# A change to a kernel

A Trainium2 kernel in Tile. Each change is traced through the code before it is run; then its result is given, and at the end why.

## The inputs

The reference program's inputs, by name, type and shape:

~~~text
x: float32 [625, 512]
src: int32 [20625]
dst: int32 [20625]
edge_type_2: int32 [20625]
L0_gnn_basis1: float32 [30, 512, 512]
L0_gnn_att1: float32 [2, 30]
L0_gnn_gate_w1: float32 [2, 512, 1]
L0_gnn_root1: float32 [512, 512]
L0_gnn_bias1: float32 [512]
L0_gnn_basis2: float32 [30, 512, 512]
L0_gnn_att2: float32 [2, 30]
L0_gnn_gate_w2: float32 [2, 512, 1]
L0_gnn_root2: float32 [512, 512]
L0_gnn_bias2: float32 [512]
L0_mix_W_qkv: float32 [512, 1536]
L0_mix_W_out: float32 [512, 512]
L0_mix_b_out: float32 [512]
L0_ffn_Wr: float32 [512, 8]
L0_ffn_br: float32 [8]
L0_ffn_W1: float32 [8, 512, 512]
L0_ffn_b1: float32 [8, 512]
L0_ffn_W2: float32 [8, 512, 512]
L0_ffn_b2: float32 [8, 512]
L1_gnn_W1: float32 [512, 128]
L1_gnn_b1: float32 [128]
L1_gnn_a1s: float32 [128]
L1_gnn_a1d: float32 [128]
L1_gnn_Wsk1: float32 [512, 128]
L1_gnn_bsk1: float32 [128]
L1_gnn_g1: float32 [128]
L1_gnn_be1: float32 [128]
L1_gnn_Wh1: float32 [16, 128, 512]
L1_gnn_bh1: float32 [16, 512]
L1_gnn_Wh2: float32 [16, 512, 128]
L1_gnn_bh2: float32 [16, 128]
L1_gnn_Wsk2: float32 [128, 1024]
L1_gnn_bsk2: float32 [1024]
L1_gnn_W2: float32 [128, 1024]
L1_gnn_b2: float32 [1024]
L1_gnn_a2s: float32 [1024]
L1_gnn_a2d: float32 [1024]
L1_gnn_g2: float32 [1024]
L1_gnn_be2: float32 [1024]
L1_gnn_Wsk3: float32 [1024, 512]
L1_gnn_bsk3: float32 [512]
L1_gnn_W3: float32 [1024, 512]
L1_gnn_b3: float32 [512]
L1_gnn_a3s: float32 [512]
L1_gnn_a3d: float32 [512]
L1_gnn_g3: float32 [512]
L1_gnn_be3: float32 [512]
L1_mix_Wq: float32 [512, 512]
L1_mix_Wkv: float32 [1024, 512]
L1_ffn_Wg: float32 [512, 8]
L1_ffn_W1: float32 [8, 512, 128]
L1_ffn_b1: float32 [8, 128]
L1_ffn_W2: float32 [8, 128, 512]
L1_ffn_b2: float32 [8, 512]
~~~

## The kernel

This version passes the check below. Parts that the changes do not touch are left out, as marked.

~~~python
from contextlib import ExitStack
import concourse.bass as bass
import concourse.tile as tile
from concourse import mybir
from concourse.masks import make_identity, make_upper_triangular
from concourse._compat import with_exitstack
F32 = mybir.dt.float32
F16 = mybir.dt.float16
BF = mybir.dt.bfloat16
I32 = mybir.dt.int32
AF = mybir.ActivationFunctionType
OP = mybir.AluOpType
AX = mybir.AxisListType
PSUM = bass.MemoryType.PSUM
N = 625
P = 125
NT = 5
D = 512
KD = 4
NE = 165
ODG = 11
NW = 626
NB = 30
BGROUPS = (15, 15)
BROWS = 8
EXTRA = 4
NEAR = 2
SURE = 2
BANK = 512
NEG_BIG = -1.0e30
def cols(t):
    return slice(t * P, (t + 1) * P)
def ks(k):
    return slice(k * 128, (k + 1) * 128)
@with_exitstack
def kernel_body(ctx: ExitStack, tc: tile.TileContext, A, out: bass.AP):
    nc = tc.nc
    const = ctx.enter_context(tc.tile_pool(name="const", bufs=1))
    w8 = ctx.enter_context(tc.tile_pool(name="w8", bufs=4, side="right"))
    small = ctx.enter_context(tc.tile_pool(name="small", bufs=3))
    x = const.tile([P, NT, D], F32, name="x")
    xv = const.tile([P, NT, 4 * 129], F32, name="xn")
    xn = xv[:, :, :D]
    xnT = const.tile([128, KD, N], F32, name="xnT")
    cnt0 = const.tile([P, NT, N], F32, name="cnt0")
    cnt1 = const.tile([P, NT, N], F32, name="cnt1")
    ident = const.tile([128, 128], F32, name="ident")
    make_identity(nc, ident)
    eps5 = const.tile([128, 1], F32, name="eps5")
    nc.gpsimd.memset(eps5, 1e-5)
    ones = const.tile([P, 1], F32, name="ones")
# ... lines 52 to 54 left out
    def evac(dst, src):
        turn[0] += 1
        if scalar_only[0] or turn[0] % 2:
            nc.scalar.copy(dst, src)
        else:
            nc.vector.tensor_copy(dst, src)
    def load_w(src, name="w"):
        k = src.shape[0] // 128
        t = w8.tile([128, k, src.shape[1]], F32, tag="w", name=name)
        nc.sync.dma_start(t, src.rearrange("(k p) m -> p k m", p=128))
        return t
    def load_small(pool, src, name):
        t = pool.tile(list(src.shape), F32, name=name)
        nc.sync.dma_start(t, src)
        return t
    def load_row(pool, src, name, p=P):
        t = pool.tile([p, src.shape[0]], F32, name=name)
        nc.sync.dma_start(t, src.partition_broadcast(p))
        return t
    def load_row_sum(pool, a, b, name):
        t = load_row(pool, a, name)
        u = load_row(pool, b, name + "_b")
        nc.gpsimd.tensor_add(t, t, u)
        return t
    def layernorm(src, width, dst, g=None, be=None, leaky=False, tiles=range(NT)):
        for t in tiles:
            n = (width + BANK - 1) // BANK
            w = width // n
            st = small.tile([P, n, 6], F32, name="ln_st")
            for i in range(n):
                nc.vector.bn_stats(st[:, i, :], src(t)[:, i * w:(i + 1) * w])
            mv = small.tile([P, 2], F32, name="ln_mv")
            nc.vector.bn_aggr(mv, st)
            sd = small.tile([P, 1], F32, name="ln_sd")
            nc.scalar.activation(sd, mv[:, 1:2], AF.Sqrt, bias=eps5[:P])
            rs = small.tile([P, 1], F32, name="ln_rs")
# ... lines 91 to 99 left out
    def transpose_rows(psum, src, dst, t, k0=0):
        n = src.shape[1] // 128
        pt = psum.tile([128, n, 128], F32, name="ps1")
        for k in range(n):
            nc.tensor.transpose(pt[:, k, :P], src[:, ks(k)], ident[:P, :P])
        evac(dst[:, k0:k0 + n, cols(t)], pt[:, :, :P])
    def mm_nodes(ps, pairs):
        m = pairs[0][0].shape[1]
        for lo, hi in ((0, BANK), (BANK, N)):
            for i, (l, r) in enumerate(pairs):
                nc.tensor.matmul(ps[:m, lo:hi], l, r[:, lo:hi], start=(i == 0),
                                 stop=(i == len(pairs) - 1))
    def mm(ps, pairs):
        for i, (l, r) in enumerate(pairs):
            nc.tensor.matmul(ps, l, r, start=(i == 0), stop=(i == len(pairs) - 1))
    def feature_map(ps, dst, pool, p, **kw):
        n = dst.shape[-1]
        e = pool.tile([128, N], F32, name="fm", **kw)
        nc.scalar.activation(e[:p, :n], ps, AF.Relu, scale=-1.0)
        nc.scalar.activation(e[:p, :n], e[:p, :n], AF.Exp, scale=-1.0)
        nc.vector.scalar_tensor_tensor(dst, ps, 0.0, e[:p, :n], op0=OP.max, op1=OP.add)
    esrc = ctx.enter_context(ExitStack())
    wpool = esrc.enter_context(tc.tile_pool(name="wmix", bufs=1))
    keep = esrc.enter_context(tc.tile_pool(name="keepA", bufs=2))
    featA = esrc.enter_context(tc.tile_pool(name="featA", bufs=1))
    basis_pool = esrc.enter_context(tc.tile_pool(name="basis", bufs=3))
    stage_pool = esrc.enter_context(tc.tile_pool(name="stage", bufs=2))
    rowsA = esrc.enter_context(tc.tile_pool(name="rowsA", bufs=1))
    adj = ExitStack()
    epool = adj.enter_context(tc.tile_pool(name="edges", bufs=1))
    ohp = adj.enter_context(tc.tile_pool(name="onehot", bufs=9))
    dec = adj.enter_context(tc.tile_pool(name="decode", bufs=1))
    aps = adj.enter_context(tc.tile_pool(name="adj_ps", bufs=1, space=PSUM))
    early2 = adj.enter_context(tc.tile_pool(name="ps2a", bufs=1, space=PSUM))
    early1 = adj.enter_context(tc.tile_pool(name="ps1a", bufs=2, space=PSUM))
    mps = adj.enter_context(tc.tile_pool(name="mix_ps", bufs=2, space=PSUM))
    banks = [early2, early1, lambda: mps.tile([128, D], F32, name="mix")]
    def two_banks():
        return banks[0].tile([128, 2 * BANK], F32, name="ps2")
    def one_bank():
        return banks[1].tile([128, BANK], F32, name="ps1")
    def mix_bank():
        return banks[2]()
    edges_i = epool.tile([P, 3, NE], I32, name="edges_i")
# ... lines 144 to 148 left out
    attT = rowsA.tile([NB, 2], F32, name="attT")
    nc.sync.dma_start(attT, A["L0_gnn_att1"].rearrange("r b -> b r"))
    att2 = rowsA.tile([128, 2 * NB], F32, name="att2")
    nc.sync.dma_start(att2, A["L0_gnn_att2"].rearrange("r b -> (r b)").partition_broadcast(128))
    gw = [load_small(rowsA, A[f"L0_gnn_gate_w{i}"], f"gw{i}") for i in (1, 2)]
    edges = epool.tile([P, 2, NE], F32, name="edges")
    nc.vector.tensor_copy(edges, edges_i[:, 0:2, :])
    iota_i = dec.tile([P, NW], I32, tag="vf", name="iota_i")
    nc.gpsimd.iota(iota_i, pattern=[[1, NW]], base=0, channel_multiplier=0)
    iota = epool.tile([P, NW], F16, name="iota")
    nc.vector.tensor_copy(iota, iota_i)
    def node_field():
        prod = epool.tile([P, NE], I32, name="prod")
        nc.vector.tensor_scalar(prod, edges_i[:, 1, :], 8389.0, None, op0=OP.mult)
        tq = epool.tile([P, NE], I32, name="tq")
        nc.vector.tensor_single_scalar(tq, prod, 20, OP.arith_shift_right)
        d = epool.tile([P, NE], F16, name="dmod")
        nc.vector.scalar_tensor_tensor(d, tq, -float(P), edges[:, 1, :], op0=OP.mult, op1=OP.add)
        r2 = epool.tile([P, NE], F32, tag="prod", name="r2")
        nc.vector.tensor_scalar(r2, edges_i[:, 2, :], 0.0, 2.0, op0=OP.not_equal, op1=OP.mult)
        ex = epool.tile([P, NE], I32, name="ex")
        nc.vector.scalar_tensor_tensor(ex, tq, 4.0, r2, op0=OP.mult, op1=OP.add)
        nc.vector.tensor_scalar(ex, ex, 127.0, None, op0=OP.add)
        w = epool.tile([P, NE], I32, name="wbits")
# ... lines 173 to 175 left out
    main0 = aps.tile([128, BANK], F32, name="main")
    tail0 = aps.tile([128, NW - BANK], F32, name="tail")
    def count_group(g):
        c0 = g * ODG
        od = ohp.tile([P, ODG, 128], BF, name="odg", bufs=2)
        nc.vector.tensor_tensor(od, iota[:, None, :128].to_broadcast([P, ODG, 128]),
                                dmod[:, c0:c0 + ODG, None].to_broadcast([P, ODG, 128]), OP.is_equal)
        for c in range(c0, c0 + ODG):
            os_ = ohp.tile([P, NW], BF, name="os")
            nc.vector.tensor_scalar(os_, iota, edges[:, 0, c:c + 1], wfield[:, c:c + 1],
                                    op0=OP.is_equal, op1=OP.mult)
            nc.tensor.matmul(main0, od[:, c - c0, :], os_[:, :BANK], start=c == 0, stop=c == NE - 1)
            nc.tensor.matmul(tail0, od[:, c - c0, :], os_[:, BANK:], start=c == 0, stop=c == NE - 1)
    def decode_fields(main, tail):
        vf = dec.tile([P, NW], F32, name="vf")
        nc.scalar.copy(vf[:, :BANK], main[:P])
        nc.scalar.copy(vf[:, BANK:], tail[:P])
        mx = dec.tile([P, 2], F32, name="vmax")
        nc.vector.tensor_reduce(mx[:, 0:1], vf, AX.X, OP.max)
        nc.vector.tensor_scalar(mx[:, 1:2], mx[:, 0:1], float(4 ** 10), 1.0e6, op0=OP.is_ge, op1=OP.mult)
        vi = dec.tile([P, NW], I32, name="vi")
        nc.vector.tensor_scalar(vi, vf, float(2 ** 24 - 1), None, op0=OP.min)
        sums = dec.tile([P, 11], F32, name="sums")
        for k in range(10):
            part = dec.tile([P, NW], I32, name="part", bufs=3)
            nc.vector.tensor_scalar(part, vi, 2 * k, 3, op0=OP.arith_shift_right, op1=OP.bitwise_and)
            nc.scalar.activation((cnt1 if k % 2 else cnt0)[:, k // 2, :], part[:, :N], AF.Copy,
                                 accum_out=sums[:, k:k + 1])
        nc.vector.tensor_copy(sums[:, 10:11], mx[:, 1:2])
        tot = dec.tile([P, 1], F32, name="tot")
        nc.vector.tensor_reduce(tot, sums, AX.X, OP.add)
        return tot
    def not_counts(tot):
        ps = one_bank()
        nc.tensor.matmul(ps[:1, :1], ones, tot, start=True, stop=True)
        flag = const.tile([1, 1], I32, name="flag")
        nc.vector.tensor_scalar(flag, ps[:1, :1], float(P * NE), None, op0=OP.not_equal)
        return flag
    def count_any():
        nc.gpsimd.memset(cnt0, 0.0)
        nc.gpsimd.memset(cnt1, 0.0)
        with tc.For_i(0, NE, 1) as c:
            some = dec.tile([P, 3], I32, name="some")
            for i, n in enumerate(("src", "dst", "edge_type_2")):
                nc.sync.dma_start(some[:, i:i + 1], A[n].rearrange("(p c) -> p c", p=P)[:, bass.ds(c, 1)])
            ends = dec.tile([P, 3 + NT], F32, name="some_f")
            nc.vector.tensor_copy(ends[:, 0:1], some[:, 0:1])
# ... lines 223 to 226 left out
            os_ = [ohp.tile([P, NW], BF, name="os") for _ in range(2)]
# ... lines 228 to 230 left out
            for t in range(NT):
                od = ohp.tile([P, 128], BF, name="od", bufs=1)
                nc.vector.tensor_scalar(od, iota[:, :128], ends[:, 3 + t:4 + t], None, op0=OP.is_equal)
                for r, cnt in ((0, cnt0), (1, cnt1)):
                    main = aps.tile([128, BANK], F32, name="main")
                    tail = aps.tile([128, NW - BANK], F32, name="tail")
# ... lines 237 to 240 left out
    def mix_bases_1(wpool):
        w = wpool.tile([128, 2, KD * D], F32, name="wmix")
        src = A["L0_gnn_basis1"].rearrange("b (i c) o -> i b c o", c=BROWS)
        acc = [None]
        def step(q):
# ... lines 246 to 248 left out
            bt = basis_pool.tile([128, KD, D], F32, name="basis")
# ... lines 250 to 256 left out
            if g == 1:
                sg = stage_pool.tile([128, D], F32, name="stage")
                nc.scalar.copy(sg, acc[0])
                for j in range(4):
                    k, p0 = (i0 + j) // 16, 8 * ((i0 + j) % 16)
                    nc.gpsimd.dma_start(w[p0:p0 + 8, :, k * D:(k + 1) * D], sg[32 * j:32 * j + 16, :])
        return w, [lambda q=q: step(q) for q in range(32)]
    def mix_bases_2(wpool):
        w = wpool.tile([128, 2, KD * D], F32, name="wmix")
        for b in range(NB):
            bt = basis_pool.tile([128, KD, D], F32, name="basis")
# ... lines 268 to 276 left out
    def nodes_tile(pool, name):
        return pool.tile([P, NT, D], F32, tag="a", name=name)
    def feats_tile(pool, name):
        return pool.tile([128, KD, N], F32, tag="a", name=name)
    def ones_column(v):
        return v.rearrange("p (a b) -> p a b", b=129)
    def key_value_sums(kvb, kphi, v, p):
        ps = one_bank()
        mm(ps[:, :129], [(kphi[:, t, ks(p)], v[:, t, 129 * p:129 * p + 129]) for t in range(NT)])
        for j in range(2):
            h = slice(64 * j, 64 * j + 64)
            nc.vector.tensor_copy(kvb[h, p, h], ps[h, h])
            nc.vector.tensor_copy(kvb[h, p, 128 + j:129 + j], ps[h, 128:129])
    def mixed_values(r, z, qT, kvb, t, times=None):
        ps = two_banks()
        for p in range(4):
            c = BANK * (p // 2) + 130 * (p % 2)
            mm(ps[:P, c:c + 130], [(qT[:, p, cols(t)], kvb[:, p, :])])
        o = ps[:P].rearrange("p (b c) -> p b c", c=BANK)[:, :, :260].rearrange("p b (i c) -> p b i c", c=130)
        z4 = z.rearrange("p (b i j) -> p b i j", b=2, i=2)
# ... lines 297 to 304 left out
    kphi = keep.tile([P, NT, 516], F32, tag="a", name="kphi")
    v = keep.tile([P, NT, 516], F32, tag="a", name="v")
    qT = featA.tile([128, KD, N], F32, name="qT")
    kvb = const.tile([128, 4, 130], F32, name="kvb")
    nc.gpsimd.memset(kvb, 0.0)
    def key(t):
        ps = one_bank()
        mm(ps[:P], [(xnT[:, k, cols(t)], wk[:, k, :]) for k in range(KD)])
        feature_map(ps[:P], kphi[:, t, :D], dec, P, tag="part", bufs=3)
    def value(t):
        ps = one_bank()
        mm(ps[:P], [(xnT[:, k, cols(t)], wv[:, k, :]) for k in range(KD)])
        d = ones_column(v[:, t, :])
        nc.scalar.copy(d[:, :, :128], ps[:P].rearrange("p (a b) -> p a b", b=128))
        nc.gpsimd.memset(d[:, :, 128:129], 1.0)
    def query(m):
        ps = two_banks()
        mm_nodes(ps, [(wq[:, k, ks(m)], xnT[:, k, :]) for k in range(KD)])
        feature_map(ps[:, :N], qT[:, m, :], dec, 128, tag="part", bufs=3)
    pieces = [lambda f=f, t=t: f(t) for f in (key, value) for t in range(NT)]
    pieces += [lambda m=m: query(m) for m in range(KD)]
# ... lines 326 to 330 left out
    for n in BGROUPS:
        k = BROWS * n
        pick = rowsA.tile([NB, 128], F32, name="att_pick")
# ... lines 334 to 337 left out
        mask = rowsA.tile([128, BROWS], F32, name="att_mask", bufs=2)
        nc.vector.tensor_reduce(mask[:k], ident[:k, :k].rearrange("p (b c) -> p c b", b=n), AX.X, OP.add)
        a = rowsA.tile([128, 32], F32, name=f"att1_{b0}")
# ... lines 341 to 346 left out
    for i in range(2):
        g = rowsA.tile([128, KD, 32], F32, name=f"gwp{i}")
# ... lines 349 to 351 left out
    strips = rowsA.tile([128, 2], F32, name="strips")
    nc.vector.tensor_reduce(strips, ident.rearrange("p (k c) -> p c k", k=4)[:, 0:2, :], AX.X, OP.add)
    row, part = (stage_pool.tile([128, D], F32, name="stage")[:1] for _ in range(2))
    nc.scalar.dma_start(row, A["L0_gnn_bias1"][None, :])
    bias3 = rowsA.tile([65, D], BF, name="bias3")
    nc.gpsimd.memset(bias3, 0.0)
    ones3 = rowsA.tile([65, P], BF, name="ones3")
# ... lines 359 to 365 left out
    def mix(n=1):
        for step in steps[:n]:
            step()
        del steps[:n]
# ... lines 370 to 387 left out
        for _ in range(0 if g == 2 else 2 if g in (5, 8) else 1):
# ... lines 389 to 400 left out
    ps2 = ctx.enter_context(tc.tile_pool(name="ps2", bufs=2, space=PSUM))
    ps1 = ctx.enter_context(tc.tile_pool(name="ps1", bufs=4, space=PSUM))
    banks[:] = [ps2, ps1, one_bank]
    lpool = ctx.enter_context(tc.tile_pool(name="late", bufs=1, side="right"))
    wpool2 = esrc.enter_context(tc.tile_pool(name="wmix2", bufs=1))
    act = esrc.enter_context(tc.tile_pool(name="actR", bufs=2))
    tmpA = esrc.enter_context(tc.tile_pool(name="tmpR", bufs=1))
# ... lines 408 to 411 left out
    def gate_sums(psg, layer, t):
        ps = one_bank()
        for k in range(KD):
            nc.tensor.matmul(ps[32 * k:32 * k + 32, :P], gwp[layer - 1][:, k, :], xnT[:, k, cols(t)],
                             start=True, stop=True)
        g = tmpA.tile([128, P], F32, name="gsum", bufs=2)
        nc.scalar.copy(g, ps[:, :P])
        return lambda: mm(psg[:P, 2 * t:2 * t + 2], [(g, strips)])
    def gates_of(psg):
        gate = tmpA.tile([P, NT, 2], F32, name="gate")
        nc.scalar.activation(gate.rearrange("p t r -> p (t r)"), psg[:P, :2 * NT], AF.Sigmoid)
        return gate
    def aggregated(layer, gate, between=lambda: None):
        yT = []
        for r, cnt in ((0, cnt0), (1, cnt1)):
# ... lines 427 to 429 left out
            y = keep.tile([128, KD, N], F32, tag="a", name=f"yT{layer}_{r}")
# ... lines 431 to 437 left out
    def dense(ps, pairs, first, last):
        for i, (l, r) in enumerate(pairs):
            nc.tensor.matmul(ps[:P], l, r, start=first and i == 0, stop=last and i == len(pairs) - 1)
    def relation_pairs(yT, wm, t):
        return [(yT[r][:, k, cols(t)], wm[:, r, k * D:(k + 1) * D]) for r in range(2) for k in range(KD)]
    psg = one_bank()
    waiting = None
# ... lines 445 to 448 left out
        waiting = late
# ... lines 450 to 453 left out
    waiting = None
    for t in range(NT):
        r = attn[:, t, :]
        z = small.tile([P, 8], F32, name="z")
# ... lines 458 to 460 left out
        waiting = lambda r=r, t=t: transpose_rows(ps1, r, qT, t)
# ... lines 462 to 466 left out
    for n in ("L0_gnn_bias2", "L0_mix_b_out"):
        row = stage_pool.tile([128, D], F32, name="stage")
# ... lines 469 to 481 left out
        with tc.high_priority(offset=400):
# ... lines 483 to 487 left out
    def own_pairs(t):
        return ([(xnT[:, k, cols(t)], root2[:, k, :]) for k in range(KD)]
                + [(attnT[:, k, cols(t)], wout[:, k, :]) for k in range(KD)])
# ... lines 491 to 499 left out
    xd = tc.dram_tile([(8 + EXTRA) * 128, D], F32, name="xd")
    yd = tc.dram_tile([(8 + EXTRA) * 128, D], F32, name="yd")
    zero = stage_pool.tile([128, D], F32, name="stage")
    nc.gpsimd.memset(zero, 0.0)
    for i in range(8 + EXTRA):
        nc.gpsimd.dma_start(xd[128 * i:128 * i + 128, :], zero)
    for i in range(7 + SURE, 8 + EXTRA):
        nc.gpsimd.dma_start(yd[128 * i:128 * i + 128, :], zero)
    def iota_row(width, step, base, name, pool=lpool):
        ti = pool.tile([P, width], I32, name=name + "_i")
        nc.gpsimd.iota(ti, pattern=[[step, width]], base=base, channel_multiplier=0)
        tf = pool.tile([P, width], F32, name=name)
        nc.vector.tensor_copy(tf, ti)
        return tf
# ... lines 514 to 516 left out
    before = lpool.tile([P, P], F32, name="before")
    make_upper_triangular(nc, before, val=1.0, diag=True)
    allp = lpool.tile([P, P], F32, name="allp")
# ... lines 520 to 523 left out
    past = lpool.tile([P, NT + 1, 8], F32, name="past")
    nc.gpsimd.memset(past[:, 0, :], 0.0)
    def expert(w, e, name, pool):
        t = pool.tile([128, KD, D], F32, tag="w", name=name)
        nc.sync.dma_start(t, w[e].rearrange("(k p) m -> p k m", p=128))
        return t
    def load_expert(i, e):
        pool = w8 if i % 6 < 2 else wexp
        return expert(A["L0_ffn_W1"], e, "w1e", pool), expert(A["L0_ffn_W2"], e, "w2e", pool)
    weights = [load_expert(0, 0)]
    logits = [one_bank()]
    lg = lpool.tile([P, NT, 8], F32, name="lg")
    mx = lpool.tile([P, NT], F32, name="mx")
    oh = lpool.tile([P, NT, 8], F32, name="oh")
    pick = lpool.tile([P, NT], F32, name="pick")
    def routed(t):
        if t == NT - 1:
            logits.append(one_bank())
        mm(logits[-1][:P, 8 * t:8 * t + 8], [(xnT[:, k, cols(t)], wr[:, 8 * k:8 * k + 8]) for k in range(KD)])
    def chosen(ps, lo, hi):
        n, ts = hi - lo, slice(lo, hi)
        nc.vector.tensor_add(lg[:, ts, :], ps[:P, 8 * lo:8 * hi].rearrange("p (t e) -> p t e", e=8),
                             br[:, None, :].to_broadcast([P, n, 8]))
        nc.vector.tensor_reduce(mx[:, ts], lg[:, ts, :], AX.X, OP.max)
        nc.vector.tensor_tensor(oh[:, ts, :], lg[:, ts, :], mx[:, ts, None].to_broadcast([P, n, 8]), OP.is_equal)
        nc.vector.tensor_mul(oh[:, ts, :], oh[:, ts, :], down[:, None, :].to_broadcast([P, n, 8]))
        nc.vector.tensor_reduce(pick[:, ts], oh[:, ts, :], AX.X, OP.max)
        nc.vector.tensor_tensor(oh[:, ts, :], oh[:, ts, :], pick[:, ts, None].to_broadcast([P, n, 8]), OP.is_equal)
        for t in range(lo, hi):
            nc.vector.tensor_add(past[:, t + 1, :], past[:, t, :], oh[:, t, :])
# ... lines 554 to 560 left out
        with tc.high_priority(offset=400):
# ... lines 562 to 572 left out
    lpool2 = ctx.enter_context(tc.tile_pool(name="late2", bufs=1, side="right"))
    up = iota_row(128, 1, 1, "up", lpool2)
    row_i = lpool2.tile([128, 1], I32, name="row_i")
    nc.gpsimd.iota(row_i, pattern=[[0, 1]], base=128 * (7 + SURE), channel_multiplier=1)
    last_row = lpool2.tile([128, 1], F32, name="last_row")
# ... lines 578 to 585 left out
    def norm_and_transpose():
        layernorm(lambda t: x[:, t, :], D, lambda t: xn[:, t, :])
        for t in range(NT):
            transpose_rows(ps1, xn[:, t, :], xnT, t)
    def softmax8(pool, ps, bias=None):
        lg = pool.tile([P, NT, 8], F32, name="lg")
# ... lines 592 to 595 left out
        mx = pool.tile([P, NT], F32, name="mx")
# ... lines 597 to 599 left out
        sm = pool.tile([P, NT], F32, name="sm")
# ... lines 601 to 604 left out
    def router(pool, wr, bias=None):
        ps = one_bank()
        for t in range(NT):
            mm(ps[:P, 8 * t:8 * t + 8], [(xnT[:, k, cols(t)], wr[:, 8 * k:8 * k + 8]) for k in range(KD)])
        return softmax8(pool, ps[:P, :8 * NT].rearrange("p (t e) -> p t e", e=8), bias)
    cnt, neg = cnt0, cnt1
    def loops_added(behind):
        far = lpool2.tile([P, 1], F32, name="far")
        nc.vector.tensor_scalar(far, behind[:, 0:1], 0.0, NEG_BIG, op0=OP.mult, op1=OP.add)
        for t in range(NT):
            nc.gpsimd.tensor_add(cnt0[:, t, :], cnt0[:, t, :], cnt1[:, t, :])
            nc.gpsimd.tensor_add(cnt0[:, t, cols(t)], cnt0[:, t, cols(t)], ident[:P, :P])
            nc.vector.tensor_scalar(cnt1[:, t, :], cnt0[:, t, :], 0.0, far, op0=OP.is_equal, op1=OP.mult)
    junk_pool = []
    def weight_dot(dst, w, a):
        junk = junk_pool[-1].tile([128, w.shape[1]], BF, tag="junk", name="junk", bufs=1)
        nc.vector.scalar_tensor_tensor(junk[:w.shape[0]], w, 1.0, a, op0=OP.mult, op1=OP.mult,
                                       accum_out=dst)
    with ExitStack() as st:
        rows = st.enter_context(tc.tile_pool(name="rowsB", bufs=1))
        gather_pool = ExitStack()
        xgp = gather_pool.enter_context(tc.tile_pool(name="xgp", bufs=8 + SURE - NEAR, side="right"))
        wexp = st.enter_context(tc.tile_pool(name="wexp", bufs=8))
        hp = st.enter_context(tc.tile_pool(name="hB", bufs=3))
        weights += [load_expert(i, i) for i in (1, 2)]
        ps = one_bank()
        mm(ps[:P, 0:40], [(before, oh.rearrange("p t e -> p (t e)")),
                          (allp, past[:, :NT, :].rearrange("p t e -> p (t e)"))])
        pse = one_bank()
        mm(pse[:P, :8], [(allp, past[:, NT, :])])
        n_e = pse[:P, :8]
        rk = rows.tile([P, NT, 8], F32, name="rk")
        nc.vector.tensor_mul(rk, oh, ps[:P, 0:40].rearrange("p (t e) -> p t e", e=8))
        near = []
        def one_hot(e):
            sel = hp.tile([128, NT, 128], F32, tag="sel", name="sel", bufs=NEAR)[:P]
            nc.vector.tensor_tensor(sel, up[:, None, :].to_broadcast([P, NT, 128]),
                                    rk[:, :, e:e + 1].to_broadcast([P, NT, 128]), OP.is_equal)
            near.append(sel)
        one_hot(0)
        rank = rows.tile([P, NT], F32, name="rank")
        nc.vector.tensor_reduce(rank, rk, AX.X, OP.add)
        xe = rows.tile([P, 8], F32, name="xe")
# ... lines 648 to 650 left out
        ends = [rows.tile([P, 8], F32, name=f"ends{i}") for i in range(3)]
# ... lines 652 to 656 left out
        start = rows.tile([P, 8], F32, name="start")
# ... lines 658 to 660 left out
        lo = rows.tile([P, NT], F32, name="lo")
        hi = rows.tile([P, NT], F32, name="hi")
        pr = rows.tile([P, NT, 8], F32, name="pr")
        nc.vector.tensor_mul(pr, oh, first[:, None, :].to_broadcast([P, NT, 8]))
        nc.vector.tensor_reduce(lo, pr, AX.X, OP.add)
        pr2 = rows.tile([P, NT, 8], F32, name="pr2")
# ... lines 667 to 670 left out
        slot = rows.tile([P, NT], I32, name="slot")
        nc.vector.tensor_add(slot, lo, hi)
        for e in range(1, NEAR):
            one_hot(e)
        def choices():
            done = rows.tile([1, EXTRA, 8], F32, name="done")
            nc.vector.tensor_tensor(done, cur[:1, None, :].to_broadcast([1, EXTRA, 8]),
                                    blocks[:1, :, None].to_broadcast([1, EXTRA, 8]), OP.is_le)
            eid = rows.tile([1, EXTRA], F32, name="eid")
            nc.vector.tensor_reduce(eid, done, AX.X, OP.add)
            eid_i = rows.tile([1, EXTRA], I32, name="eid_i")
            nc.vector.tensor_scalar(eid_i, eid, 7.0, None, op0=OP.min)
            more = rows.tile([1, 1], I32, name="more")
# ... lines 684 to 686 left out
            top = lpool2.tile([P, NT], F32, name="top")
# ... lines 688 to 691 left out
        for t in range(NT):
            sc = nc.gpsimd.indirect_dma_start(
                out=xd, out_offset=bass.IndirectOffsetOnAxis(ap=slot[:, t:t + 1], axis=0),
                in_=xn[:, t, :], in_offset=None)
            for other in scatters:
                tc.declare_no_dep(sc.ins, other.ins, reason="no slot is used twice")
            scatters.append(sc)
        eid_i, more, top = choices()
        def gathered(i):
            t = xgp.tile([128, D], F32, tag="xg", name="xg")
            nc.sync.dma_start(t, xd[128 * i:128 * i + 128, :])
            return t
        def bias_row(i):
            brow = hp.tile([128, D], F32, name="b2row")
            nc.sync.dma_start(brow, A["L0_ffn_b2"][i].partition_broadcast(128))
            return brow
        brows = {i: bias_row(i) for i in range(3)}
        xg = [None] * NEAR + [gathered(i) for i in range(NEAR, 8 + SURE)]
        weights += [load_expert(i, i) for i in (3, 4, 5)]
        def block(i):
            if i < 8:
                brow = brows[i] if i in brows else bias_row(i)
                w1, w2 = weights[i] if i < 6 else load_expert(i, i)
                bias = b1[:, 4 * i:4 * i + 4]
            else:
                brow = hp.tile([128, D], F32, name="b2row")
                e = nc.values_load(eid_i[:, i - 8:i - 7], engines=(mybir.EngineType.SP,), min_val=0, max_val=7)
                with tc.high_priority(offset=400):
                    w1, w2 = load_expert(i, e)
                bias = hp.tile([128, 4], F32, name="b1x")
                nc.sync.dma_start(bias, A["L0_ffn_b1"].rearrange("p (e m) -> p e m", m=4)[:, e, :])
                nc.sync.dma_start(brow, A["L0_ffn_b2"][e].partition_broadcast(128))
            xgT = hp.tile([128, KD, 128], F32, name="xgT")
            pt = one_bank().rearrange("p (k q) -> p k q", q=128)
            if i < NEAR:
                for k in range(KD):
                    mm(pt[:, k, :], [(xn[:, t, ks(k)], near[i][:, t, :]) for t in range(NT)])
            else:
                src = xg[i] if i < 8 + SURE else gathered(i)
                for k in range(KD):
                    nc.tensor.transpose(pt[:, k, :], src[:, ks(k)], ident)
            nc.scalar.copy(xgT, pt)
            hT = hp.tile([128, KD, 128], F32, name="hTe")
            ps = one_bank().rearrange("p (k q) -> p k q", q=128)
            for m in range(KD):
                mm(ps[:, m, :], [(w1[:, k, ks(m)], xgT[:, k, :]) for k in range(KD)])
            for m in range(KD):
                if m % 2:
                    nc.scalar.activation(hT[:, m, :], ps[:, m, :], AF.Relu, bias=bias[:, m:m + 1])
                else:
                    nc.vector.tensor_scalar(hT[:, m, :], ps[:, m, :], bias[:, m:m + 1], 0.0, op0=OP.add, op1=OP.max)
            def rest():
                ps = two_banks()
                mm(ps[:, :D], [(hT[:, k, :], w2[:, k, :]) for k in range(KD)])
                ye = hp.tile([128, D], F32, name="ye")
                nc.vector.tensor_add(ye, ps[:, :D], brow)
                if i == 7 + SURE:
                    return ye
                (nc.sync if i > 7 + SURE else nc.gpsimd).dma_start(yd[128 * i:128 * i + 128, :], ye)
            return rest
        wl1 = []
        def scores():
            w = w8.tile([128, KD, 258], F32, tag="w", name="wl1")
            junk_pool.append(rows)
            for i, n in ((0, "L1_gnn_W1"), (130, "L1_gnn_Wsk1")):
                nc.sync.dma_start(w[:, :, i:i + 128], A[n].rearrange("(k p) m -> p k m", p=128))
            for k in range(KD):
                for i in range(2):
                    weight_dot(w[:, k, 128 + i:129 + i], w[:, k, :128], a1[i])
            wl1.append(w)
        def last_rows():
            sf = rows.tile([P, NT], F32, name="sf")
            nc.vector.tensor_add(sf, lo, hi)
            ps = two_banks().rearrange("p (t q) -> p t q", q=128)
            for t in range(NT):
                nc.tensor.transpose(ps[:, t, :P], sf[:, t:t + 1].to_broadcast([P, 128]), ident[:P, :P])
            sel = hp.tile([128, NT, 128], F32, tag="sel", name="sel_last", bufs=NEAR)[:, :, :P]
            nc.vector.tensor_scalar(sel, ps[:, :NT, :P], last_row, None, op0=OP.is_equal)
            return sel
        rest = block(0)
        for i in range(1, 8 + SURE):
            if i == 3:
                loops_added(slot)
            if i == 4:
                sel_last = last_rows()
            if i == 7 + SURE:
                scores()
            after = block(i)
            rest()
            rest = after
        ye = rest()
        full = nc.values_load(more, min_val=0, max_val=1)
        with tc.If(full > 0):
            for i in range(8 + SURE, 8 + EXTRA):
                block(i)()
        yg = [xgp.tile([128, D], F32, tag="xg", name="yg")[:P] for _ in range(NT)]
        for t in range(NT):
            nc.gpsimd.indirect_dma_start(out=yg[t], out_offset=None, in_=yd,
                                         in_offset=bass.IndirectOffsetOnAxis(ap=slot[:, t:t + 1], axis=0))
        held = []
        for t in range(NT):
            if t % 2 == 0:
                pair = two_banks() if t < NT - 1 else one_bank()
            held.append(pair[:P, BANK * (t % 2):BANK * (t % 2) + D])
            mm(held[t], [(sel_last[:, t, :], ye)])
        wl1 = wl1[0]
    def leaky(v):
        nc.vector.scalar_tensor_tensor(v, v, 0.2, v, op0=OP.mult, op1=OP.max)
    with ExitStack() as st:
        rows = st.enter_context(tc.tile_pool(name="rowsC", bufs=1))
        gp = st.enter_context(tc.tile_pool(name="gatC", bufs=2))
        junk_pool.append(gp)
        g1p = st.enter_context(tc.tile_pool(name="gat1C", bufs=1))
        mp = st.enter_context(tc.tile_pool(name="mixC", bufs=1))
        mt = st.enter_context(tc.tile_pool(name="mixCt", bufs=2))
        def source_row(s):
            ps = two_banks().rearrange("p (t q) -> p t q", q=128)
            for t in range(NT):
                nc.tensor.transpose(ps[:P, t, :P], s[:, t, 0:1].to_broadcast([P, P]), ident[:P, :P])
            sb = gp.tile([P, NT, P], F32, name="s_src", bufs=1)
            nc.scalar.copy(sb, ps[:P, :NT, :P])
            return sb.rearrange("p t q -> p (t q)")
        class Attention:
            def __init__(self, s):
                self.s, self.sb = s, source_row(s)
                self.den = small.tile([P, NT], F32, name="den")
                self.cT = g1p.tile([P, NT, N], F32, name="cT")
                self.w = []
                for t in range(NT):
                    self.tile(t)
                self.rd = small.tile([P, NT], F32, name="rd")
                nc.vector.reciprocal(self.rd, self.den)
            def tile(self, t):
                sd = self.s[:, t, 1:2]
                w = gp.tile([P, N], F32, name="gat_w")
                m = small.tile([P, 3], F32, name="gat_m")
                nc.vector.tensor_tensor_reduce(out=w, in0=neg[:, t, :], in1=self.sb, op0=OP.add, op1=OP.max,
                                               scale=1.0, scalar=-3.0e38, accum_out=m[:, 0:1])
                e = gp.tile([P, N], F32, name="gat_e")
                nc.scalar.activation(e, w, AF.Identity, bias=sd, scale=1.0)
                leaky(e)
                nc.vector.tensor_scalar(m[:, 1:2], m[:, 0:1], sd, -1.0, op0=OP.add, op1=OP.mult)
                nc.vector.scalar_tensor_tensor(m[:, 2:3], m[:, 1:2], 0.2, m[:, 1:2], op0=OP.mult, op1=OP.min)
                nc.scalar.activation(e, e, AF.Exp, bias=m[:, 2:3])
                nc.vector.tensor_tensor_reduce(out=w, in0=e, in1=cnt[:, t, :], op0=OP.mult, op1=OP.add,
                                               scale=1.0, scalar=0.0, accum_out=self.den[:, t:t + 1])
                pt = two_banks().rearrange("p (t q) -> p t q", q=128)
                fill()
                for j in range(NT):
                    nc.tensor.transpose(pt[:P, j, :P], w[:, cols(j)], ident[:P, :P])
                evac(self.cT[:, :, cols(t)], pt[:P, :NT, :P])
        fillers = []
        def fill(n=1):
            for f in fillers[:n]:
                f()
            del fillers[:n]
        kphi = nodes_tile(mp, "kphi1")
        qT = mp.tile([128, KD, N], F32, name="qT1")
        w_ = {}
        def key(t):
            ps = one_bank()
            mm(ps[:P], [(xnT[:, k, cols(t)], w_["k"][:, k, :]) for k in range(KD)])
            feature_map(ps[:P], kphi[:, t, :], mt, P)
        def value(t):
            ps = one_bank()
            mm(ps[:P], [(xnT[:, k, cols(t)], w_["v"][:, k, :]) for k in range(KD)])
            v = xv[:, t, :].rearrange("p (a b) -> p a b", b=129)
            nc.scalar.mul(v[:, :, :128], ps[:P].rearrange("p (a b) -> p a b", b=128), 1.0 / N)
            nc.gpsimd.memset(v[:, :, 128:129], 1.0)
        def query(m):
            ps = two_banks()
            mm_nodes(ps, [(w_["q"][:, k, ks(m)], xnT[:, k, :]) for k in range(KD)])
            feature_map(ps[:, :N], qT[:, m, :], mt, 128)
        def kv(p):
            key_value_sums(kvb, kphi, xv, p)
        def mixed(t):
            z = mt.tile([P, 8], F32, name="z")
            r = mt.tile([128, N], F32, name="fm")[:P, :D]
            mixed_values(r, z, qT, kvb, t, float(N))
            nc.vector.tensor_add(x[:, t, :], x[:, t, :], r)
        w_["k"] = load_w(A["L1_mix_WkvT"][:, 0:512], "wk1")
        w_["v"] = load_w(A["L1_mix_WkvT"][:, 512:1024], "wv1")
        y1 = g1p.tile([P, NT, 128], F32, name="y1")
        y1T = g1p.tile([128, N], F32, name="y1T")
        in_order = tc.manual_schedule(engines={mybir.EngineType.PE})
        in_order.__enter__()
        with ExitStack() as s1:
            lp = s1.enter_context(tc.tile_pool(name="gat1", bufs=1))
            h1 = lp.tile([P, NT, 130], F32, name="h1")
            sk1 = lp.tile([P, NT, 128], F32, name="sk1")
            sc1 = h1[:, :, 128:130]
            def scaled(t, m):
                nc.vector.scalar_tensor_tensor(x[:, t, :], m, top[:, t:t + 1], x[:, t, :], op0=OP.mult, op1=OP.add)
            def arrived(t):
                scaled(t, yg[t])
                st6 = small.tile([P, 6], F32, name="ln_st")
                nc.vector.bn_stats(st6, x[:, t, :])
                mv = small.tile([P, 2], F32, name="ln_mv")
                nc.vector.bn_aggr(mv, st6)
                sd = small.tile([P, 1], F32, name="ln_sd")
                nc.scalar.activation(sd, mv[:, 1:2], AF.Sqrt, bias=eps5[:P])
                return mv, sd
            def normal(t, mv, sd):
                rs = small.tile([P, 2], F32, name="ln_rs2")
                nc.vector.reciprocal(rs[:, 0:1], sd)
                nc.vector.tensor_scalar(rs[:, 1:2], mv[:, 0:1], rs[:, 0:1], -1.0, op0=OP.mult, op1=OP.mult)
                nc.scalar.activation(xn[:, t, :], x[:, t, :], AF.Identity, scale=rs[:, 0:1], bias=rs[:, 1:2])
            def turned(t):
                pt = one_bank().rearrange("p (k q) -> p k q", q=128)
                for k in range(KD):
                    nc.tensor.transpose(pt[:, k, :P], xn[:, t, ks(k)], ident[:P, :P])
                return pt
            def projected(t, pt):
                nc.scalar.copy(xnT[:, :, cols(t)], pt[:, :, :P])
                ps = one_bank()
                mm(ps[:P, :258], [(xnT[:, k, cols(t)], wl1[:, k, :]) for k in range(KD)])
                return ps
            def placed(t, ps):
                nc.scalar.copy(h1[:, t, :], ps[:P, :130])
                nc.vector.tensor_add(sk1[:, t, :], ps[:P, 130:258], bb1)
            with tc.manual_schedule(engines={mybir.EngineType.DVE, mybir.EngineType.Activation}):
                for t in range(NT):
                    scaled(t, held[t])
                stats, pts, sums = {0: arrived(0)}, {}, {}
                for t in range(NT + 2):
# ... lines 917 to 926 left out
            hp = s1.enter_context(tc.tile_pool(name="heads", bufs=2))
# ... lines 928 to 931 left out
            for t in range(NT):
                ps = one_bank()
                mm(ps[:P, :128], [(att.cT[:, j, cols(t)], h1[:, j, :128]) for j in range(NT)])
                nc.vector.scalar_tensor_tensor(y1[:, t, :], ps[:P, :128], att.rd[:, t:t + 1], sk1[:, t, :],
                                               op0=OP.mult, op1=OP.add)
# ... lines 937 to 943 left out
            acc = lp.tile([128, N], F32, name="acc")
            def first_half(h):
                hm = feats_tile(hp, "hm")
                for m in range(KD):
                    ps = two_banks()
                    mm_nodes(ps, [(wh[h // 4][0][:, h % 4, ks(m)], y1T)])
                    b = bh1[:, 4 * h + m:4 * h + m + 1]
                    if m % 2:
                        nc.scalar.activation(hm[:, m, :], ps[:, :N], AF.Relu, bias=b)
                    else:
                        nc.vector.tensor_scalar(hm[:, m, :], ps[:, :N], b, 0.0, op0=OP.add, op1=OP.max)
                return hm
            def second_half(h, hm):
                sg = acc if h == 0 else hp.tile([128, N], F32, name="sg")
                for lo, hi in ((0, BANK), (BANK, N)):
                    ps = one_bank()[:, :hi - lo]
                    mm(ps, [(wh[h // 4][1][:, 4 * (h % 4) + m, :], hm[:, m, lo:hi]) for m in range(KD)])
                    nc.scalar.activation(sg[:, lo:hi], ps, AF.Sigmoid, bias=bh2[:, h:h + 1])
                if h:
                    nc.vector.tensor_add(acc, acc, sg)
            wh = []
            behind = None
            for h in range(16):
                if h % 4 == 0:
                    wh1 = w8.tile([128, 4, 512], F32, tag="w", name="wh1")
                    nc.sync.dma_start(wh1, A["L1_gnn_Wh1"][h:h + 4].rearrange("h p k -> p h k"))
                    wh2 = w8.tile([128, 16, 128], F32, tag="w", name="wh2")
# ... lines 971 to 980 left out
        with ExitStack() as s2:
            lp = s2.enter_context(tc.tile_pool(name="gat2", bufs=1))
            wl2 = w8.tile([128, 2, 1024], F32, tag="w", name="wl2")
            for i, n in enumerate(("L1_gnn_W2", "L1_gnn_Wsk2")):
                nc.sync.dma_start(wl2[:, i, :], A[n])
            wa2 = rows.tile([128, 2], F32, name="wa2")
            for i, n in enumerate(("L1_gnn_a2s", "L1_gnn_a2d")):
                a2 = gp.tile([128, 1024], F32, name="a_row", bufs=1)
                nc.sync.dma_start(a2, A[n].partition_broadcast(128))
                weight_dot(wa2[:, i:i + 1], wl2[:, 0, :], a2)
            gb = rows.tile([16, 128], F32, name="gb")
            nc.sync.dma_start(gb[0:8, :], A["L1_gnn_g2"].rearrange("(k p) -> k p", p=128))
            nc.sync.dma_start(gb[8:16, :], A["L1_gnn_be2"].rearrange("(k p) -> k p", p=128))
            y2T = lp.tile([128, 8, N], F32, name="y2T")
            with tc.tile_pool(name="rows2", bufs=1) as rp:
                y2 = rp.tile([P, NT, 1024], F32, name="y2")
                bb2 = load_row(rp, A["L1_gnn_b2"], "bb2")
                bsk2 = gp.tile([128, 1024], F32, name="a_row", bufs=1)
# ... lines 999 to 1002 left out
                gbT = rows.tile([128, 16], F32, name="gbT")
                nc.vector.tensor_copy(gbT, ps[:, :16])
                query(0)
                sc2 = rp.tile([P, NT, 2], F32, name="sc2")
                ps = one_bank()
                for t in range(NT):
                    mm(ps[:P, 2 * t:2 * t + 2], [(y1T[:, cols(t)], wa2)])
                nc.vector.tensor_copy(sc2.rearrange("p t i -> p (t i)"), ps[:P, :2 * NT])
                def skip(t):
                    for c in range(2):
                        ps = one_bank()
                        mm(ps[:P], [(y1T[:, cols(t)], wl2[:, 1, c * BANK:(c + 1) * BANK])])
                        o = y2[:, t, c * BANK:(c + 1) * BANK]
                        nc.vector.tensor_add(o, ps[:P], bb2[:, c * BANK:(c + 1) * BANK])
                def nodes_again():
                    for lo, hi in ((0, 3), (3, NT)):
                        ps = one_bank().rearrange("p (t q) -> p t q", q=128)
                        for t in range(lo, hi):
                            nc.tensor.transpose(ps[:P, t - lo, :], y1T[:, cols(t)], ident)
                        evac(y1[:, lo:hi, :], ps[:P, :hi - lo, :])
# ... lines 1023 to 1026 left out
                aT = rp.tile([128, N], F32, name="aT")
                ps = two_banks()
                mm_nodes(ps, [(y1[:, j, :], att.cT[:, j, :]) for j in range(NT)])
                nc.scalar.copy(aT, ps[:, :N])
                kv(0)
                kv(1)
                def second(t):
                    ps = two_banks()
                    for c in range(2):
                        mm(ps[:P, c * BANK:(c + 1) * BANK],
                           [(aT[:, cols(t)], wl2[:, 0, c * BANK:(c + 1) * BANK])])
                    nc.vector.scalar_tensor_tensor(y2[:, t, :], ps[:P], att.rd[:, t:t + 1], y2[:, t, :],
                                                   op0=OP.mult, op1=OP.add)
                    st6 = small.tile([P, 2, 6], F32, name="ln_st2")
                    for i in range(2):
                        nc.vector.bn_stats(st6[:, i, :], y2[:, t, i * BANK:(i + 1) * BANK])
                    mv = small.tile([P, 2], F32, name="ln_mv")
                    nc.vector.bn_aggr(mv, st6)
                    sd = small.tile([P, 1], F32, name="ln_sd")
                    nc.scalar.activation(sd, mv[:, 1:2], AF.Sqrt, bias=eps5[:P])
                    rs = small.tile([P, 2], F32, name="ln_rs2")
# ... lines 1048 to 1050 left out
                def columns(t):
                    for c in range(2):
                        pt = one_bank().rearrange("p (k q) -> p k q", q=128)
                        for k in range(4):
                            nc.tensor.transpose(pt[:, k, :P], y2[:, t, ks(4 * c + k)], ident[:P, :P])
                        for k in range(4 * c, 4 * c + 4):
                            nc.scalar.activation(y2T[:, k, cols(t)], pt[:, k % 4, :P], AF.Identity,
                                                 scale=gbT[:, k:k + 1], bias=gbT[:, 8 + k:9 + k])
                        leaky(y2T[:, 4 * c:4 * c + 4, cols(t)])
# ... lines 1060 to 1062 left out
                sc3 = rows.tile([P, NT, 2], F32, name="sc3")
                def third(t):
                    ps = one_bank()
                    mm(ps[:P], [(y2T[:, k, cols(t)], w3[k // 4][:, k % 4, :]) for k in range(8)])
                    nc.scalar.copy(h3[:, t, :], ps[:P])
                    for i in range(2):
                        weight_dot(sc3[:, t, i:i + 1], h3[:, t, :], a3[i])
# ... lines 1070 to 1078 left out
            lp = s2.enter_context(tc.tile_pool(name="gat3", bufs=1))
# ... lines 1080 to 1083 left out
            sk3 = lp.tile([P, NT, D], F32, name="sk3")
            def skip3(t):
                ps = one_bank()
                mm(ps[:P], [(y2T[:, k, cols(t)], ws3[k // 4][:, k % 4, :]) for k in range(8)])
                nc.vector.tensor_add(sk3[:, t, :], ps[:P], bb3)
            third(NT - 1)
# ... lines 1090 to 1092 left out
            rowsD = ctx.enter_context(tc.tile_pool(name="rowsD", bufs=1, side="right"))
            wg = load_small(rowsD, A["L1_ffn_Wg"], "wg")
            logits = one_bank()
            def routed(t):
                transpose_rows(ps1, xn[:, t, :], xnT, t)
                mm(logits[:P, 8 * t:8 * t + 8], [(xnT[:, k, cols(t)], wg[:, 8 * k:8 * k + 8]) for k in range(KD)])
            for t in range(NT):
                ps = one_bank()
                mm(ps[:P], [(att.cT[:, j, cols(t)], h3[:, j, :]) for j in range(NT)])
                nc.vector.scalar_tensor_tensor(sk3[:, t, :], ps[:P], att.rd[:, t:t + 1], sk3[:, t, :],
                                               op0=OP.mult, op1=OP.add)
# ... lines 1104 to 1111 left out
    with ExitStack() as st:
        rows = st.enter_context(tc.tile_pool(name="rowsE", bufs=1))
        hp = st.enter_context(tc.tile_pool(name="hD", bufs=2))
        b1 = load_small(rows, A["L1_ffn_b1"], "fb1")
        b2 = load_small(rows, A["L1_ffn_b2"], "fb2")
        twos = rows.tile([8, P], F32, name="twos")
# ... lines 1118 to 1120 left out
        for c in range(2):
            t_ = w8.tile([128, 16, 128], F32, tag="w", name="fw1")
# ... lines 1123 to 1125 left out
        for c in range(2):
            t_ = w8.tile([128, 4, 512], F32, tag="w", name="fw2")
# ... lines 1128 to 1130 left out
        m8 = rows.tile([P, NT, 8], F32, name="m8")
        for t in range(NT):
            nc.vector.max(m8[:, t, :], probs[:, t, :])
        tot = rows.tile([P, NT], F32, name="s2")
        nc.vector.tensor_add(tot, m8[:, :, 0], m8[:, :, 1])
        nc.vector.reciprocal(tot, tot)
        tp = rows.tile([P, NT, 2], F32, name="tp")
        nc.vector.tensor_mul(tp, m8[:, :, 0:2], tot[:, :, None].to_broadcast([P, NT, 2]))
        pb = [rows.tile([128, NT, P], F32, name=f"pb{i}") for i in range(2)]
        hs = rows.tile([128, 8, N], F32, name="hs")
        def hidden(e):
            ps = two_banks()
            mm_nodes(ps, [(w1[e // 4][:, 4 * (e % 4) + k, :], xnT[:, k, :]) for k in range(KD)])
            return ps
        def gated(e, ps):
            gs = []
            for i in range(2):
                gt = hp.tile([128, N], F32, name=f"gelu{i}")
                nc.vector.tensor_mul(gt, ps[:, :N], pb[i].rearrange("p t q -> p (t q)"))
                nc.scalar.activation(gt, gt, AF.Gelu, bias=b1[:, e:e + 1])
                gs.append(gt)
            (nc.vector if e == 7 else nc.gpsimd).tensor_add(hs[:, e, :], gs[0], gs[1])
        ps = one_bank()
        mm(ps[:P], [(twos, b2)])
        brow = rows.tile([P, D], F32, name="brow")
# ... lines 1156 to 1168 left out
        def summed(ps, t, es):
            for e in es:
                nc.tensor.matmul(ps[:P], hs[:, e, cols(t)], w2[e // 4][:, e % 4, :], start=e == 0, stop=e == 7)
# ... lines 1172 to 1174 left out
        for t in range(NT):
# ... lines 1176 to 1181 left out
            ot = hp.tile([P, D], F32, name="ot")
# ... lines 1183 to 1185 left out
def _slices(a, m):
    return a.reshape(-1, 128, m).transpose(1, 0, 2).reshape(128, -1)
_LAYOUT = {
# ... lines 1189 to 1199 left out
_RENAME = {"L1_mix_Wq": "L1_mix_WqT", "L1_mix_Wkv": "L1_mix_WkvT"}
def kernel(**inputs):
# ... lines 1202 to 1208 left out
    for name, a in inputs.items():
# ... lines 1210 to 1212 left out
        aps[_RENAME.get(name, name)] = nc.dram_tensor(
            f"in_{name}_dram", a.shape, _mybir.dt.from_np(a.dtype), kind="ExternalInput").ap()
    out = nc.dram_tensor("out_0_dram", (N, D), F32, kind="ExternalOutput").ap()
# ... lines 1216 to 1220 left out
~~~

## The check

Each version is built for the chip and then run in the instruction-level simulator with its race detector on. The run must end, and the outputs must be finite and agree with the reference within bounds. A version can fail by a data race, a semaphore race, a deadlock, NaN or inf, wrong values, a read of memory that it has not written, or a refusal by the build. The simulator fills memory that was never written with NaN and refuses most reads of bytes that still belong to an earlier tile. Tile gives a tile its slot at its first write; tiles of one tag take their slots in the order in which the code first writes them, while other ready work may be reordered; a deadlock over slots is found when the kernel is built.

## Change 1, to the kernel above

~~~diff
--- before.py
+++ after.py
@@ -8,6 +8,7 @@
 F16 = mybir.dt.float16
 BF = mybir.dt.bfloat16
 I32 = mybir.dt.int32
+F32R = mybir.dt.float32r
 AF = mybir.ActivationFunctionType
 OP = mybir.AluOpType
 AX = mybir.AxisListType
@@ -746,7 +747,10 @@
                 ye = hp.tile([128, D], F32, name="ye")
                 nc.vector.tensor_add(ye, ps[:, :D], brow)
                 if i == 7 + SURE:
-                    return ye
+                    parts = [xgp.tile([128, D], F32R, tag="xg", name=f"ye_part{j}") for j in range(2)]
+                    nc.scalar.copy(parts[0], ye)
+                    nc.vector.tensor_sub(parts[1], ye, parts[0].bitcast(F32))
+                    return parts
                 (nc.sync if i > 7 + SURE else nc.gpsimd).dma_start(yd[128 * i:128 * i + 128, :], ye)
             return rest
         wl1 = []
@@ -765,7 +769,7 @@
             ps = two_banks().rearrange("p (t q) -> p t q", q=128)
             for t in range(NT):
                 nc.tensor.transpose(ps[:, t, :P], sf[:, t:t + 1].to_broadcast([P, 128]), ident[:P, :P])
-            sel = hp.tile([128, NT, 128], F32, tag="sel", name="sel_last", bufs=NEAR)[:, :, :P]
+            sel = hp.tile([128, NT, 128], F32R, tag="sel", name="sel_last", bufs=NEAR)[:, :, :P]
             nc.vector.tensor_scalar(sel, ps[:, :NT, :P], last_row, None, op0=OP.is_equal)
             return sel
         rest = block(0)
@@ -784,16 +788,16 @@
         with tc.If(full > 0):
             for i in range(8 + SURE, 8 + EXTRA):
                 block(i)()
-        yg = [xgp.tile([128, D], F32, tag="xg", name="yg")[:P] for _ in range(NT)]
-        for t in range(NT):
-            nc.gpsimd.indirect_dma_start(out=yg[t], out_offset=None, in_=yd,
-                                         in_offset=bass.IndirectOffsetOnAxis(ap=slot[:, t:t + 1], axis=0))
         held = []
         for t in range(NT):
             if t % 2 == 0:
                 pair = two_banks() if t < NT - 1 else one_bank()
             held.append(pair[:P, BANK * (t % 2):BANK * (t % 2) + D])
-            mm(held[t], [(sel_last[:, t, :], ye)])
+            mm(held[t], [(sel_last[:, t, :], part) for part in ye])
+        yg = [xgp.tile([128, D], F32, tag="xg", name="yg")[:P] for _ in range(NT)]
+        for t in range(NT):
+            nc.gpsimd.indirect_dma_start(out=yg[t], out_offset=None, in_=yd,
+                                         in_offset=bass.IndirectOffsetOnAxis(ap=slot[:, t:t + 1], axis=0))
         wl1 = wl1[0]
     def leaky(v):
         nc.vector.scalar_tensor_tensor(v, v, 0.2, v, op0=OP.mult, op1=OP.max)
~~~

### Trace

1. The diff, hunk by hunk.
   - Header: `F32R = mybir.dt.float32r` is added.
   - `rest()` at `i == 7 + SURE` (block 9): it returns two F32R tiles [128, 512] from `xgp`, tag "xg", instead of `ye`. A ScalarE copy and a VectorE subtraction are added.
   - `last_rows`: the "sel" tile becomes F32R, shape unchanged.
   - Tail: the `held` loop moves ahead of the `yg` gathers, and each `mm` has two pairs instead of one.

2. Names and values. `ye = rest()` after the loop calls block 9's closure: at i = 9, `after = block(9)`, `rest()` runs block 8's tail, then `rest = after`. The list of two tiles is thus bound to `ye`, and `for part in ye` iterates it. No later printed line uses `ye` as a tile. The name resolves.

3. Who writes the parts? `nc.scalar.copy(parts[0], ye)` fills all 128 × 512. `tensor_sub(parts[1], ye, parts[0].bitcast(F32))` fills the other, reading part 0 at the same 4-byte width. All operands are in SBUF and start at partition 0, so VectorE's two inputs share a quadrant. The ScalarE-to-VectorE dependency goes through a tracked tile, so Tile emits the wait.

4. Slots of "xg": `bufs=8 + SURE - NEAR` = 8. First writes in code order: gathered 2 to 9 take eight slots; parts 0 and 1 are the ninth and tenth; gathered 10 and 11 inside the `If` come next; then `yg` 0 to 4. Each tile is 2,048 bytes per partition, F32R included, so the slot size does not grow.
   Do the parts wait on something later? They need two old tiles to be released. The transposes of xg[2] and xg[3] in blocks 2 and 3 precede block 9's tail, so two slots are free. Gathered 10 and 11 can use those of xg[4] and xg[5].

5. Can the gathers deadlock against the parts? At most two parts and five `yg` tiles are alive together, 7 of 8, once 10 and 11 are consumed inside the `If`. With strict rotation, positions run parts 0,1; gathered 2,3; `yg` 4,5,6,7,0. The fifth `yg` would then need part 0's slot, whose last readers are the `held` matmuls. In the new order those are coded before the gather and need only `sel_last`, the parts and PSUM. No edge leads back from `yg`, so no cycle forms.

6. PSUM for `held`: t = 0,1 share one `two_banks()`, t = 2,3 the second, t = 4 a `one_bank()`. `ps2` has two buffers and earlier holders are evacuated by printed readers, block 9's by `tensor_add(ye, ps[:, :D], brow)`. For each t, `mm` starts on the first part and stops on the second, into its own 2 KiB bank. No second group opens in that bank between the two, so the `first_mm` clearing rule on the Trainium skill's PSUM page does no harm.

7. `sel_last` contents: five transposes write `ps[:, t, :P]` on all 128 partitions, and the comparison writes [128, 5, 125]. The matmul reads `sel_last[:, t, :]`, exactly 125 written columns. The tag still has 4-byte elements and two slots; near[0] was consumed in block 0, before i = 4.

8. Operand legality. Both matmul operands are float32r and written as that type by compute instructions, with fp32 output in PSUM. The moving operand has 512 columns, one bank; stationary is 128 × 125. Could the odd 125 be refused? The PSUM page names float32r matmuls, forcing col_grp, and states no even-count rule; the Trainium skill does not say more. This stays a residual doubt, not a finding.

9. Values: if float32r drops low bits, part 0 holds the rounded `ye` and part 1 the remainder. The selector is 0 or 1, exact in either type, so the products sum back close to `ye`. If nothing is rounded, part 1 is zero. Rows of `xd` were zeroed, so `ye` is finite in unused rows.

10. `yg` reads `yd` as before; its writes in blocks 0 to 8 and in the `If` still precede in code, and block 9's rows there remain zeros. The closing of `gather_pool` is not in the printed lines; the diff does not alter it.

11. Weighing: the riskiest new access is the fifth `yg` landing in a part's slot, closed by `mm(held[t], [(sel_last[:, t, :], part) for part in ye])` now standing before the gathers. Remaining risk is a build refusal of the float32r operands. A pass is expected.

Verdict before the run: it passes the check (chance of passing: 83 in 100).

### Result

The version passed the check. It also gave the right result on a Trainium2 chip.

## Why change 1 passed

A near version deadlocked:

~~~text
DeadlockException: Deadlock detected!
Tile wh2_3911 (needed by I-3912, InstDMACopy from kernel.py::975) is waiting for a slot of tag 'w' of pool 'w8' (bufs=4); all of that tag's slots are held by wh1_3909, wk1_3481, wl1_3214, wv1_3483.
Tile xgT_3332 (needed by I-3313, BassTileConditionalBlock from kernel.py::788) is waiting for a slot of tag 'xgT' (without tag= or offset=, a tile's tag is its name) of pool 'hB' (bufs=3); only 2 of that tag's slots are held (by ye_part0_3295, ye_part1_3296), but this control-flow block can't start until as many are free as its body uses.
If the tiles on a line above must be live at the same time, raise bufs= for their tag or give some of them another tag.
[cut]
~~~

From that version to this one:

~~~diff
--- before.py
+++ after.py
@@ -748,5 +748,5 @@
                 nc.vector.tensor_add(ye, ps[:, :D], brow)
                 if i == 7 + SURE:
-                    parts = [hp.tile([128, D], F32R, tag="xgT", name=f"ye_part{j}") for j in range(2)]
+                    parts = [xgp.tile([128, D], F32R, tag="xg", name=f"ye_part{j}") for j in range(2)]
                     nc.scalar.copy(parts[0], ye)
                     nc.vector.tensor_sub(parts[1], ye, parts[0].bitcast(F32))
@@ -789,8 +789,4 @@
             for i in range(8 + SURE, 8 + EXTRA):
                 block(i)()
-        yg = [xgp.tile([128, D], F32, tag="xg", name="yg")[:P] for _ in range(NT)]
-        for t in range(NT):
-            nc.gpsimd.indirect_dma_start(out=yg[t], out_offset=None, in_=yd,
-                                         in_offset=bass.IndirectOffsetOnAxis(ap=slot[:, t:t + 1], axis=0))
         held = []
         for t in range(NT):
@@ -799,4 +795,8 @@
             held.append(pair[:P, BANK * (t % 2):BANK * (t % 2) + D])
             mm(held[t], [(sel_last[:, t, :], part) for part in ye])
+        yg = [xgp.tile([128, D], F32, tag="xg", name="yg")[:P] for _ in range(NT)]
+        for t in range(NT):
+            nc.gpsimd.indirect_dma_start(out=yg[t], out_offset=None, in_=yd,
+                                         in_offset=bass.IndirectOffsetOnAxis(ap=slot[:, t:t + 1], axis=0))
         wl1 = wl1[0]
     def leaky(v):
~~~

The place most likely to break is the slots of the two parts, because they stay live across `with tc.If(full > 0)`: block 9 writes them before it, and the `held` matmuls read them after it.

The near version put them in `hp`, tag "xgT", three slots. The message says the conditional block "can't start until as many are free as its body uses", with two held by `ye_part0_3295` and `ye_part1_3296`. Its body runs `block(10)` and `block(11)`, each writing an `xgT`. One slot was free, so likely two were needed. The parts are freed only by matmuls coded after the `If`. The full "w" tag in the message is likely downstream. The message supplies the rule.

Here `xgp.tile([128, D], F32R, tag="xg", ...)` moves them to a tag with 8 + 2 − 2 = 8 slots. Gathered 2 to 9 have been read by the transposes of blocks 2 to 9, so two parts plus gathered 10 and 11 need four. "xgT" keeps its three slots for the blocks.

Afterwards five `yg` and two parts need seven of eight. Whether coding the `held` matmuls before the gathers is needed was not run.

The trace in hindsight. Steps 4 and 5 decided it: they count the parts, gathered 10 and 11 and the `yg` tiles against eight slots. The gap is the rule, as the message puts it, that the `If` "can't start until as many are free as its body uses"; the trace never states it, though step 4's two tiles for the `If` fit beside the two parts. The final step ranked the fifth `yg` as riskiest, while the near run shows the `If` entry was the exposed place. Step 8's doubt about 125 float32r columns is settled for the build and, by the reported chip result, for the chip. Step 10 left the closing of `gather_pool` to unprinted lines.

To carry over. When a tile stays live across a Tile `If`, check that its tag still has as many free slots as the body uses for tiles first written in it, since the message shows the block could not start otherwise here and the tile's readers stand after it.
